# A change to a kernel

A Trainium2 kernel in raw Bass. Each change is traced through the code before it is run; then its result is given, and at the end why.

## The inputs

From the reference program:

~~~python
kernel_name = 'mk_adj_resnorm_d2_adj_r2_546a28'
_drawn_inputs = setup_inputs
def setup_inputs(seed: int=0):
    np.random.seed(seed)
    _w = jnp.asarray
    def _rec_inputs():
        import jax
        import jax.numpy as jnp
        _gk = jax.random.key(seed)
        x = -0.0004776 + 1.001 * jax.random.normal(jax.random.fold_in(_gk, 1), (1354, 512), jnp.float32)
        _a = jax.random.bernoulli(jax.random.fold_in(_gk, 2), 0.00295421, (1354, 1354))
        _a = jnp.logical_or(_a, jnp.eye(1354, dtype=bool))
        _af = _a.astype(jnp.float32)
        adj = _af
        return (x, adj)
    x, adj = _rec_inputs()
    def _L0_gnn_setup():
        import jax, jax.numpy as jnp
        import numpy as np
        N, H, E, HEADS = (1500, 512, 10000, 8)
        DK = H // HEADS
        key = jax.random.key(seed)
        k1, k2, k3, k4 = jax.random.split(key, 4)
        inst_feature = jax.random.normal(k1, (N, H), dtype=jnp.float32)
        rel_pair_index = jax.random.randint(k2, (E, 2), 0, N, dtype=jnp.int64)
        agg = jnp.zeros((N, N), dtype=jnp.float32)
        agg = agg.at[rel_pair_index[:, 0], rel_pair_index[:, 1]].set(1.0)
        agg = agg.at[jnp.arange(N), jnp.arange(N)].set(1.0)
        std = float(np.sqrt(2.0 / (H + DK)))
        Wq = jax.random.normal(k3, (H, H), dtype=jnp.float32) * std
        Wk = jax.random.normal(k4, (H, H), dtype=jnp.float32) * std
        bq = jnp.zeros((H,), dtype=jnp.float32)
        bk = jnp.zeros((H,), dtype=jnp.float32)
        return {'inst_feature': inst_feature, 'aggregator_matrix': agg, 'rel_pair_index': rel_pair_index, 'Wq': Wq, 'bq': bq, 'Wk': Wk, 'bk': bk}
    _L0_gnn_all = _L0_gnn_setup()
    _L0_gnn_in = {k: v for k, v in _L0_gnn_all.items() if k in ('rel_pair_index', 'Wq', 'bq', 'Wk', 'bk')}
    del _L0_gnn_all
    def _L1_gnn_setup():
        import jax, jax.numpy as jnp
        import numpy as np
        N = 4096
        IN_FEATURES = 512
        OUT_FEATURES = 512
        key = jax.random.key(seed)
        k_x, k_adj, k_w, k_b = jax.random.split(key, 4)
        x = jax.random.normal(k_x, (N, IN_FEATURES), dtype=jnp.float32)
        adj = jax.random.uniform(k_adj, (N, N), dtype=jnp.float32)
        stdv = 1.0 / np.sqrt(OUT_FEATURES)
        weight = jax.random.uniform(k_w, (IN_FEATURES, OUT_FEATURES), dtype=jnp.float32, minval=-stdv, maxval=stdv)
        bias = jax.random.uniform(k_b, (OUT_FEATURES,), dtype=jnp.float32, minval=-stdv, maxval=stdv)
        return {'x': x, 'adj': adj, 'weight': weight, 'bias': bias}
    _L1_gnn_all = _L1_gnn_setup()
    _L1_gnn_in = {k: v for k, v in _L1_gnn_all.items() if k in ('weight', 'bias')}
    del _L1_gnn_all
    return {'x': x, 'adj': adj, 'L0_gnn_rel_pair_index': _L0_gnn_in['rel_pair_index'], 'L0_gnn_Wq': _L0_gnn_in['Wq'], 'L0_gnn_bq': _L0_gnn_in['bq'], 'L0_gnn_Wk': _L0_gnn_in['Wk'], 'L0_gnn_bk': _L0_gnn_in['bk'], 'L1_gnn_weight': _L1_gnn_in['weight'], 'L1_gnn_bias': _L1_gnn_in['bias']}
def setup_inputs(seed=0):
    import zlib
    import numpy as np
    out = dict(_drawn_inputs(seed))
    spreads = {'L0_gnn_bq': (0.0, 2.0), 'L0_gnn_bk': (0.0, 2.0)}
    factors = {'L0_gnn_Wq': 40.394, 'L0_gnn_Wk': 46.139, 'L1_gnn_bias': 3.95}
    for name, (base, spread) in spreads.items():
        noise = np.random.default_rng([zlib.crc32(name.encode()), seed]).standard_normal(out[name].shape)
        drawn = base * np.exp(spread * noise) if base else spread * noise
        out[name] = jnp.asarray(drawn.astype(out[name].dtype))
    for name, factor in factors.items():
        out[name] = (out[name] * factor).astype(out[name].dtype)
    return out
~~~

## The kernel

This version passes the check below. Parts that the changes do not touch are left out, as marked.

~~~python
import numpy as np
import concourse.bass as bass
from concourse import mybir
from contextlib import ExitStack
N = 1354
H = 512
E = 10000
HEADS = 8
DK = H // HEADS
P = 128
T = (N + P - 1) // P
LAST = N - (T - 1) * P
NP = T * P
KF = H // P
EP = 125
EC = E // EP
SLOTS = 64
TOP = 8
LOOKED = 40
LEFT = EC - LOOKED
EB = 4
LOOKS = (LEFT + EB - 1) // EB
HOT_PARTS = 3
WORDS_BEFORE = {2: (2,), 3: (3, 4), 4: (5, 6), 5: (7,), 6: (8, 9), 7: (10,)}
FOLDS_AFTER = {0: (2,), 2: (3, 4), 3: (5, 6), 4: (7,), 5: (8, 9), 6: (10,)}
COEFS_AFTER = {1: (2, 3), 2: (3, 5), 3: (5, 7), 4: (7, 8), 5: (8, 10), 6: (10, 11)}
LOW_AFTER = {1: (0,), 2: (1,), 3: (2,), 4: (3, 4), 5: (5,), 6: (6,), 7: (7,), 8: (8,), 9: (9,)}
LOOKS_AFTER = {T - 4: range(0, 2), T - 3: range(2, 5), T - 2: range(5, 7)}
LOOKS_IN_SUMS = 7
LOOKS_IN_MIX = {1: 7, 3: 8, 5: 9}
BIAS_ROW = SLOTS - 1
EARLY = 3
SPANS = [(0, 512), (512, 1024), (1024, N)]
UNITS = KF * len(SPANS)
HALF = H // 2
BIASES = 2 * KF
OUTS = 6
STAGES = 3
RING = 8
YS = 4
GW = H + 2
XS = 64.0
WS = 256.0
TINY = float(np.float32(1e-7))
A0 = float(np.float32(np.exp(-1e-7)))
EPS = 1e-5
FAR = 4096.0
GONE = -1e30
def resnorm_graph(nc, x, adj, pairs, pairs_left, bq, bk, w1, b1, adj_t, wq_t, wk_t, adj_diag, out):
    f32, f16, i32 = mybir.dt.float32, mybir.dt.float16, mybir.dt.int32
    i16, u8 = mybir.dt.int16, mybir.dt.uint8
    ALU, ACT, AX = mybir.AluOpType, mybir.ActivationFunctionType, mybir.AxisListType
    width = [P] * (T - 1) + [LAST]
    with ExitStack() as ctx:
        def sb(name, shape, dt=f32):
            return ctx.enter_context(nc.sbuf_tensor(name, shape, dt))
        def sem(name):
            return ctx.enter_context(nc.semaphore(name))
        row_dram = nc.dram_tensor("row_dram", [LEFT * EP], f16, kind="Internal").ap()
        col_dram = nc.dram_tensor("col_dram", [LEFT * EP], u8, kind="Internal").ap()
        sums_dram = nc.dram_tensor("sums_dram", [NP, GW], f32, kind="Internal").ap()
        adjT_dram = nc.dram_tensor("adjT_dram", [NP, NP], f16, kind="Internal").ap()
        live_map = nc.dram_tensor("live_map", [N, N], f32, kind="Internal").ap()
# ... lines 64 to 93 left out
        ones16 = sb("ones16", [P, P], f16)
# ... lines 95 to 111 left out
        ed_idx = sb("ed_idx", [P, EC], i32)
        ed_key = sb("ed_key", [P, EC])
        ed_adj = sb("ed_adj", [P, LOOKED])
        ed_bit = sb("ed_bit", [P, EC], i32)
        ed_word = sb("ed_word", [P, LEFT], i32)
        ed_junk = sb("ed_junk", [P, EC])
        ed_cand = sb("ed_cand", [P, EC])
        hot = sb("hot", [P, LEFT * EP], f16)
        left_room = hot[0:LEFT, 0:12 * EP].bitcast(f32).rearrange("c (n p two) -> c n p two", n=3, two=2)
        left_i, left, left_n = left_room[:, 0].bitcast(i32), left_room[:, 1], left_room[:, 2].bitcast(i32)
        row16 = sb("row16", [LEFT, EP], f16)
        col8 = sb("col8", [LEFT, EP], u8)
        cols = sb("cols", [P, LEFT * EP], u8)
        top_key = sb("top_key", [P, TOP])
        top_i = sb("top_i", [P, 4, TOP], i32)
# ... lines 127 to 141 left out
        def take(n):
            nonlocal at
            at += n
            return raw[:, at - n:at]
        EXTRA = SLOTS + 3
# ... lines 147 to 167 left out
        d_s = sb("d_s", [P, 24])
        tr = [ctx.enter_context(nc.psum_tensor(f"tr{i}", [P, 512], f32)) for i in range(3)]
        tr16 = [b[:, :].bitcast(f16) for b in tr]
        acc = [ctx.enter_context(nc.psum_tensor(f"acc{i}", [P, 512], f32)) for i in range(5)]
        WORD, PRE, TOT, MANY, CMP = 0, EC, EC + TOP, EC + 2 * TOP, EC + 2 * TOP + 4
        edges_loaded, left_loaded, w1_loaded, wq_loaded, wk_loaded, bias_loaded = map(sem, ("edges_loaded", "left_loaded", "w1_loaded", "wq_loaded", "wk_loaded", "bias_loaded"))
        x_loaded = [sem(f"x_loaded{i}") for i in range(T)]
        adj_loaded = [sem(f"adj_loaded{i}") for i in range(RING)]
        diag_loaded, counts_stored, idx_ready, edges_looked_up = map(sem, ("diag_loaded", "counts_stored", "idx_ready", "edges_looked_up"))
        row_stored, col_stored, row_spread, col_spread = map(sem, ("row_stored", "col_stored", "row_spread", "col_spread"))
        adjT_stored = [sem(f"adjT_stored{i}") for i in range(2)]
        y_stored = [sem(f"y_stored{i}") for i in range(YS)]
        pad_zeroed, consts, slot_consts, late_consts, bit_eye_ready = map(sem, ("pad_zeroed", "consts", "slot_consts", "late_consts", "bit_eye_ready"))
        dve_step, pool_step, edges_split = map(sem, ("dve_step", "pool_step", "edges_split"))
        x_hi, x_lo, w1_hi, w1_lo = map(sem, ("x_hi", "x_lo", "w1_hi", "w1_lo"))
        adj_cast, words_done, words_folded, table_ready = map(sem, ("adj_cast", "words_done", "words_folded", "table_ready"))
        hot_ready, looked, picked, selected = map(sem, ("hot_ready", "looked", "picked", "selected"))
        sums_done, coefs_ready = map(sem, ("sums_done", "coefs_ready"))
        y_ready, stats_ready, x1_ready, x1_hi, x1_lo = map(sem, ("y_ready", "stats_ready", "x1_ready", "x1_hi", "x1_lo"))
# ... lines 187 to 204 left out
        def adj_room(t):
            n = t % RING
            if n < STAGES:
                return stage[:, n, :]
            if n < 2 * STAGES:
                return wraw[:, (n - STAGES) * NP:(n - STAGES + 1) * NP]
            return wT[:, :, :, :].rearrange("p n k o -> p (n k o)")[:, (n - 2 * STAGES) * NP:(n - 2 * STAGES + 1) * NP]
        def rows(ap2d, t):
            return ap2d[t * P:t * P + width[t], :]
        KEYS = 1
        KEY_TURNS = 5
        ROWS = KEYS + T * KEY_TURNS
        HEAD_TURNS = 4
        TAIL = 5 + HEADS * HEAD_TURNS
        ROW_TURNS = TAIL + 9
        HALVES = ROWS + T * ROW_TURNS
        MIX = HALVES + 1
        MIX_TURNS = 2
        FINISHED = MIX + KF * MIX_TURNS
        ROW_STEPS = 8 + HEADS * 11 + 3 + 3
        def overflow(eng):
            eng.wait_ge(count_ready, 1)
            return eng.If(eng.value_load(count_i[0:1, 0:1], min_val=0, max_val=E) > SLOTS)
        def general_sp(sp):
# ... lines 229 to 239 left out
            sp.wait_ge(turn, FINISHED)
        def general_pool(pool):
            pool.wait_ge(map_idx_ready, 1)
            pool.wait_ge(map_zeroed, 16 * T)
            for c in range(EC):
                nc.gpsimd.indirect_dma_start(
                    out=live_flat, out_offset=bass.IndirectOffsetOnAxis(ap=ed_idx[0:EP, c:c + 1], axis=0),
                    in_=ones[0:EP, 0:1], in_offset=None, bounds_check=N * N - 1, oob_is_err=False).then_inc(map_marked, 16)
                pool.wait_ge(map_marked, 16 * (c + 1))
            pool.wait_ge(turn, FINISHED)
        def general_pe(pe, base):
            mm = nc.tensor.matmul
# ... lines 252 to 304 left out
        def general_act(act):
            A = nc.scalar
# ... lines 307 to 336 left out
        def general_dve(dve):
            V = nc.vector
# ... lines 339 to 341 left out
            def step(ins):
                nonlocal k
                k += 1
                ins.then_inc(general_step, 1)
                dve.wait_ge(general_step, base + k)
# ... lines 347 to 351 left out
            step(V.tensor_tensor(pos_all, pos_all, ed_lin[0:EP], ALU.add))
            V.tensor_copy(ed_idx[0:EP], pos_all).then_inc(map_idx_ready, 1)
            V.memset(d_adj, 0.0).then_inc(map_clear, 1)
            V.memset(d_live, 0.0).then_inc(turn, 1)
            dve.wait_ge(general_in, 16 * T)
            done = k
            with dve.Fori(0, T) as t:
                at = KEYS + t * KEY_TURNS
                dve.wait_ge(turn, at)
                V.tensor_copy(d_x, x32[:, bass.ds(t, 1), :].rearrange("p o h -> p (o h)")).then_inc(turn, 1)
            s = d_s
            with dve.Fori(0, T) as t:
# ... lines 364 to 412 left out
                dve.wait_ge(turn, at + TAIL + 8)
                V.tensor_copy(x_sb[:, bass.ds(t, 1), :].rearrange("p o h -> p (o h)"), d_x1).then_inc(turn, 1)
                assert k == ROW_STEPS, k
            with dve.Fori(0, T) as t:
                base = done + T * ROW_STEPS + t * 2
                k = 0
                tile = x_sb[:, bass.ds(t, 1), :]
                step(V.tensor_scalar(x1s[:, 0, bass.ds(t, 1), :], tile, XS, None, ALU.mult))
                step(V.scalar_tensor_tensor(x1s[:, 1, bass.ds(t, 1), :], tile, XS, x1s[:, 0, bass.ds(t, 1), :],
                                            ALU.mult, ALU.subtract))
            V.memset(mix[:, :, :, N:NP], 0.0).then_inc(turn, 1)
            with dve.Fori(0, KF) as f:
# ... lines 425 to 428 left out
                for b, (i, j) in enumerate(SPANS):
                    high = mix[:, 0, bass.ds(f, 1), i:j].rearrange("p o i -> p (o i)")
                    low = mix[:, 1, bass.ds(f, 1), i:j].rearrange("p o i -> p (o i)")
                    step(V.tensor_scalar(high, acc[b][:, 0:j - i], 1.0 / XS, None, ALU.mult))
                    last = V.scalar_tensor_tensor(low, acc[b][:, 0:j - i], 1.0 / XS, high, ALU.mult, ALU.subtract)
                last.then_inc(turn, 1)
            dve.wait_ge(turn, FINISHED)
        def out_bank(t):
            return (acc[3], tr[1], acc[2], acc[4], acc[0], acc[1])[t % OUTS]
        def last_bank(half):
            return (out_bank(T - 1), tr[0])[half]
        def sum_bank(i):
            return (acc[0], acc[1], tr[2])[i % 3]
        def mix_bank(u):
            return acc[(2, 4, 0, 1)[u % 4]]
        def y4(t):
            return (y if t % 4 < 2 else xd)[:, t % 2, :]
        def edge_slice(n):
            return slice(n * EB * EP, min((n + 1) * EB, LEFT) * EP)
        @block.sync
        def _(sp):
            sp.dma_start(ed_i[0:EP], pairs.rearrange("(p c) two -> p c two", p=EP)).then_inc(edges_loaded, 16)
            def load_adj(t):
                if t >= RING:
                    sp.wait_ge(adj_cast, t - RING + 1)
                sp.dma_start(adj_room(t), adj_t[t]).then_inc(adj_loaded[t % RING], 16)
            def load_x(t):
                if t == T - 1:
                    sp.wait_ge(pad_zeroed, 1)
                sp.dma_start(x_sb[0:width[t], t, :], rows(x, t)).then_inc(x_loaded[t], 16)
            load_adj(0)
            for t in range(3):
                load_x(t)
            sp.dma_start(left_i, pairs_left).then_inc(left_loaded, 16)
            load_adj(1)
            for t in range(3, T):
                load_x(t)
            for t in range(2, T):
                load_adj(t)
            sp.wait_ge(edges_split, 2)
            sp.dma_start(row_dram.rearrange("(c p) -> c p", c=LEFT), row16[:]).then_inc(row_stored, 16)
            sp.dma_start(col_dram.rearrange("(c p) -> c p", c=LEFT), col8[:]).then_inc(col_stored, 16)
            sp.wait_ge(row_stored, 16)
            sp.dma_start(hot[:, :], row_dram.partition_broadcast(P)).then_inc(row_spread, 16)
            sp.wait_ge(col_stored, 16)
            sp.dma_start(cols[:, :], col_dram.partition_broadcast(P)).then_inc(col_spread, 16)
            sp.dma_start(bias_row[:, :], b1.rearrange("(o h) -> o h", o=1)).then_inc(bias_row_loaded, 16)
            for n, b in enumerate((bq, bk)):
                for k in range(KF):
                    sp.dma_start(bias_col[:, n, k:k + 1], b[k * P:(k + 1) * P].rearrange("(p o) -> p o", o=1)).then_inc(bias_loaded, 16)
            sp.wait_ge(adj_cast, T)
            sp.dma_start(w1_raw, w1.rearrange("(k p) o -> p k o", p=P)).then_inc(w1_loaded, 16)
            for k in range(T):
                if k >= 2:
                    sp.wait_ge(adjT_stored[k % 2], 16 * (k // 2))
                sp.dma_start(adjT_dram[k * P:(k + 1) * P, :], adjT[:, k, :]).then_inc(adjT_stored[k % 2], 16)
            sp.dma_start(wT[:, 0], wq_t.rearrange("(k p) o -> p k o", p=P)).then_inc(wq_loaded, 16)
            sp.dma_start(wT[:, 1], wk_t.rearrange("(k p) o -> p k o", p=P)).then_inc(wk_loaded, 16)
            sp.wait_ge(bias_split, 2)
            sp.dma_start(stackR[BIAS_ROW:BIAS_ROW + 1, :, :], bias_hl[:, :, :]).then_inc(biased, 16)
            with overflow(sp):
                general_sp(sp)
# ... lines 491 to 498 left out
        def _(pool):
            nc.gpsimd.memset(x_sb[64:P, T - 1, :], 0.0).then_inc(pad_zeroed, 1)
            pool.wait_ge(pad_zeroed, 1)
            nc.gpsimd.memset(eps[:], EPS).then_inc(consts, 1)
            nc.gpsimd.memset(ones16[:], 1.0).then_inc(pool_step, 1)
            nc.gpsimd.memset(ones[:], 1.0).then_inc(pool_step, 1)
            nc.gpsimd.memset(ident[:], 0.0).then_inc(pool_step, 1)
            pool.wait_ge(pool_step, 3)
            nc.gpsimd.affine_select(out=ident16[:], in_=ones16[:], compare_op=ALU.is_equal, fill=0.0,
                                    base=0, pattern=[[-1, P]], channel_multiplier=1).then_inc(consts, 1)
            for k in range(T):
                nc.gpsimd.memset(power[:, k:k + 1], float(2 ** k)).then_inc(consts, 1)
            nc.gpsimd.memset(bit_eye[:, :, P:P + 1], 1.0).then_inc(consts, 1)
            nc.gpsimd.iota(row_no[:], pattern=[[P, T]], base=0, channel_multiplier=1,
                           allow_small_or_imprecise_dtypes=True).then_inc(consts, 1)
            nc.gpsimd.affine_select(out=ident[:], in_=ident[:], compare_op=ALU.not_equal, fill=1.0,
                                    base=0, pattern=[[-1, P]], channel_multiplier=1).then_inc(slot_consts, 1)
            nc.gpsimd.affine_select(out=below16[:], in_=ones16[:], compare_op=ALU.is_gt, fill=0.0,
                                    base=0, pattern=[[1, P]], channel_multiplier=-1).then_inc(slot_consts, 1)
            nc.gpsimd.iota(slot_of[:].rearrange("p (a b) -> p a b", a=2), pattern=[[0, 2], [1, SLOTS]], base=0, channel_multiplier=0,
                           allow_small_or_imprecise_dtypes=True).then_inc(slot_consts, 1)
            pool.wait_ge(idx_ready, 1)
            for c in range(LOOKED):
                nc.gpsimd.indirect_dma_start(
                    out=ed_adj[0:EP, c:c + 1], out_offset=None, in_=adj_flat,
                    in_offset=bass.IndirectOffsetOnAxis(ap=ed_idx[0:EP, c:c + 1], axis=0)).then_inc(edges_looked_up, 16)
            nc.gpsimd.memset(earlier[:], 1.0).then_inc(late_consts, 1)
            pool.wait_ge(edges_looked_up, 16 * LOOKED)
            for half in range(2):
                pool.wait_ge(late_consts, 1 + half)
                part = earlier[64 * half:64 * half + 64, :]
                nc.gpsimd.affine_select(out=part, in_=part, compare_op=ALU.is_gt, fill=0.0,
                                        base=0, pattern=[[-1, SLOTS]], channel_multiplier=1).then_inc(late_consts, 1)
            pool.wait_ge(late_consts, 3)
            nc.gpsimd.iota(col_no[:], pattern=[[1, NP]], base=0, channel_multiplier=0,
                           allow_small_or_imprecise_dtypes=True).then_inc(late_consts, 1)
            nc.gpsimd.memset(stackL[0:64, :], 1.0).then_inc(ones_laid, 1)
            pool.wait_ge(top_ready, 1)
            for c in range(TOP):
                nc.gpsimd.indirect_dma_start(
                    out=found[0:EP, c:c + 1], out_offset=None, in_=adj_flat,
                    in_offset=bass.IndirectOffsetOnAxis(ap=top_i[0:EP, 3, c:c + 1], axis=0)).then_inc(top_found, 16)
            pool.wait_ge(slot_idx_ready, 1)
            nc.gpsimd.indirect_dma_start(
                out=xobj, out_offset=None, in_=x,
                in_offset=bass.IndirectOffsetOnAxis(ap=slot_i[:, 1:2], axis=0)).then_inc(xobj_in, 16)
            nc.gpsimd.indirect_dma_start(
                out=xsub, out_offset=None, in_=x,
                in_offset=bass.IndirectOffsetOnAxis(ap=slot_i[:, 0:1], axis=0)).then_inc(xsub_in, 16)
            pool.wait_ge(counts_stored, 16)
            for b in range(YS):
                pool.wait_ge(y_stored[b], 16 * len(range(b, T, YS)))
            nc.gpsimd.indirect_dma_start(
                out=gsub, out_offset=None, in_=sums_dram,
                in_offset=bass.IndirectOffsetOnAxis(ap=slot_i[:, 0:1], axis=0)).then_inc(gsub_in, 16)
            pool.wait_ge(ones_laid, 1)
            for b in range(2):
                pool.wait_ge(adjT_stored[b], 16 * len(range(b, T, 2)))
            nc.gpsimd.indirect_dma_start(
                out=stackL[0:BIAS_ROW, :], out_offset=None, in_=adjT_dram,
                in_offset=bass.IndirectOffsetOnAxis(ap=slot_i[0:BIAS_ROW, 0:1], axis=0)).then_inc(cols_in, 16)
            for rows_in in (xsub_in, xobj_in, cols_in, gsub_in):
                pool.wait_ge(rows_in, 16)
            with overflow(pool):
                general_pool(pool)
        @block.scalar
        def _(act):
            def cast_adj(t):
                act.wait_ge(adj_loaded[t % RING], 16 * (t // RING + 1))
                nc.scalar.copy(adjT[:, :, t * P:(t + 1) * P],
                               adj_room(t).rearrange("p (k i) -> p k i", k=T)).then_inc(adj_cast, 1)
            def root(s, floor):
                return nc.scalar.activation(s[:, 10:11], s[:, 7:8], ACT.Sqrt, bias=floor)
            def high_x(t):
                act.wait_ge(x_loaded[t], 16)
                nc.scalar.mul(xs[:, 0, t, :], x_sb[:, t, :], XS).then_inc(x_hi, 1)
# ... lines 575 to 577 left out
            act.wait_ge(consts, 2)
            for k in range(T):
                nc.scalar.mul(bit_eye[:, k, 0:P], ident16[:], float(2 ** k)).then_inc(bit_eye_ready, 1)
            cast_adj(0)
            for t in range(3):
                high_x(t)
            cast_adj(1)
            for t in range(3, T):
                high_x(t)
            cast_adj(2)
            cast_adj(3)
            for i in range(T):
                act.wait_ge(moments_ready, i + 1)
                act.wait_ge(coefs_ready, i + 1)
                root(st[:, i % 2], eps_row[:, i:i + 1]).then_inc(root_ready, 1)
                act.dma_start(sums_dram[i * P:(i + 1) * P, 0:H], y4(i)).then_inc(y_stored[i % YS], 16)
                for t in range(4 + 2 * i, min(6 + 2 * i, T)):
                    cast_adj(t)
                if i == T - 1:
                    act.dma_start(sums_dram.rearrange("(t p) c -> p t c", p=P)[:, :, H:GW], counts[:, :, :]).then_inc(counts_stored, 16)
                act.wait_ge(stats_ready, i + 1)
                nc.scalar.activation(x_sb[:, i, :], y4(i), ACT.Identity, bias=st[:, i % 2, 9:10],
                                     scale=st[:, i % 2, 8:9]).then_inc(x1_ready, 1)
                act.wait_ge(x1_ready, i + 1)
                nc.scalar.mul(x1s[:, 0, i, :], x_sb[:, i, :], XS).then_inc(x1_hi, 1)
            def mix_high(u):
                i, j = SPANS[u // KF]
                act.wait_ge(mix_done, u + 1)
                nc.scalar.mul(mix[:, 0, u % KF, i:j], mix_bank(u)[:, 0:j - i], 1.0 / XS).then_inc(mix_hi, 1)
# ... lines 607 to 642 left out
            for t in range(T):
                act.wait_ge(z_moments, t + 1)
                root(st[:, t % 2], eps[:]).then_inc(z_root, 1)
                act.wait_ge(z_stats, t + 1)
                part = y4(t) if t < T - 1 else y4(t)[:, 0:HALF]
                nc.scalar.activation(part, part, ACT.Identity, bias=st[:, t % 2, 9:10],
                                     scale=st[:, t % 2, 8:9]).then_inc(z_normed, 1)
        @block.vector
        def _(dve):
            steps = 0
            def step(ins):
                nonlocal steps
                steps += 1
                ins.then_inc(dve_step, 1)
                dve.wait_ge(dve_step, steps)
            V = nc.vector
# ... lines 659 to 668 left out
            step(V.tensor_tensor(lin, lin, ein, ALU.mult))
            V.tensor_copy(ed_idx[0:EP], lin).then_inc(idx_ready, 1)
            step(V.tensor_tensor(eok, e[:, :, 0], e[:, :, 1], ALU.not_equal))
            step(V.tensor_tensor(eok, eok, ein, ALU.mult))
            step(V.scalar_tensor_tensor(ed_key[0:EP], e[:, :, 0], 2048.0, e[:, :, 1], ALU.mult, ALU.add))
            step(V.scalar_tensor_tensor(ed_key[0:EP], ed_key[0:EP], 1.0, eok, ALU.add, ALU.mult))
            def split_left():
                dve.wait_ge(left_loaded, 16)
                step(V.tensor_copy(left, left_i))
                step(V.tensor_scalar(left_n.bitcast(f32), left, 0.0, float(N), ALU.is_lt, ALU.mult))
                step(V.tensor_tensor(left, left, left_n.bitcast(f32), ALU.add))
                step(V.tensor_copy(left_n, left))
                step(V.tensor_scalar(left_n, left_n, P - 1, None, ALU.bitwise_and))
                V.tensor_copy(row16[:], left_n[:, :, 0]).then_inc(edges_split, 1)
                V.tensor_copy(col8[:], left_n[:, :, 1]).then_inc(edges_split, 1)
            def edge_bits():
                whole, block_no = ed_n[0:EP, LOOKED:EC], ed_block[0:EP, LOOKED:EC]
                step(V.tensor_copy(whole, e[:, LOOKED:EC, 1]))
                step(V.tensor_scalar(block_no, whole, 7, 15, ALU.logical_shift_right, ALU.bitwise_and))
                step(V.tensor_scalar(block_no, block_no, 127, 1 << 23, ALU.add, ALU.mult))
                step(V.tensor_copy(ed_bit[0:EP, LOOKED:EC], block_no.bitcast(f32)))
            def split_x(t):
                dve.wait_ge(x_hi, t + 1)
                V.scalar_tensor_tensor(xs[:, 1, t, :], x_sb[:, t, :], XS, xs[:, 0, t, :],
                                       ALU.mult, ALU.subtract).then_inc(x_lo, 1)
            def fold(i):
                bank, new = tr[i % 2], fold_in[:, i % 2, :]
                dve.wait_ge(words_done, i + 1)
                V.scalar_tensor_tensor(counts[:, i, 0:1], bank[:, P:P + 1], XS, two_c0[:, i:i + 1], ALU.mult, ALU.add).then_inc(dve_step, 1)
                (V.scalar_tensor_tensor(folded[:] if i == 0 else new, ident16[:], diag_bit[:, i:i + 1], bank[:, 0:P], ALU.mult, ALU.add)
                 ).then_inc(words_folded, 1)
                if i:
                    dve.wait_ge(words_folded, i + 1)
                    V.tensor_tensor(folded[:], folded[:], new, ALU.bitwise_or).then_inc(dve_step, 1)
                nonlocal steps
                steps += 2 if i else 1
            def coefs(first, last):
                dve.wait_ge(dve_step, steps)
                col = slice(first, last)
                step(V.reciprocal(gain[:, col], counts[:, col, 0]))
                step(V.tensor_tensor(inv[:, col], gain[:, col], neg_c0[:, col], ALU.mult))
                step(V.tensor_scalar(inv[:, col], inv[:, col], 1.0, None, ALU.add))
                V.scalar_tensor_tensor(eps_row[:, col], inv[:, col], EPS, inv[:, col], ALU.mult, ALU.mult).then_inc(coefs_ready, last - first)
            def moments(s, v):
                step(V.bn_stats(s[:, 0:6], v))
                return V.bn_aggr(s[:, 6:8], s[:, 0:6])
            def scale_shift(s):
                step(V.reciprocal(s[:, 8:9], s[:, 10:11]))
                return V.tensor_scalar(s[:, 9:10], s[:, 6:7], -1.0, s[:, 8:9], ALU.mult, ALU.mult)
            def hot_part(n):
                a, b = LEFT * EP * n // HOT_PARTS, LEFT * EP * (n + 1) // HOT_PARTS
                dve.wait_ge(row_spread, 16)
                V.tensor_scalar(hot[:, a:b], hot[:, a:b], row_no[:, 0:1], None, ALU.is_equal).then_inc(hot_ready, 1)
            def pick(n):
                dve.wait_ge(looked, n + 1)
                dve.wait_ge(col_spread, 16)
                part, bank = edge_slice(n), tr[n % 2]
                V.scalar_tensor_tensor(hot[:, part], cols[:, part], row_no[:, 0:1], bank[:, 0:part.stop - part.start],
                                       ALU.is_equal, ALU.mult).then_inc(picked, 1)
            def mix_low(u):
                i, j = SPANS[u // KF]
                dve.wait_ge(mix_hi, u + 1)
                V.scalar_tensor_tensor(mix[:, 1, u % KF, i:j], mix_bank(u)[:, 0:j - i], 1.0 / XS, mix[:, 0, u % KF, i:j],
                                       ALU.mult, ALU.subtract).then_inc(mix_lo, 1)
# ... lines 733 to 751 left out
            def add_sums(i):
                dve.wait_ge(sums_done, i + 1)
                dve.wait_ge(coefs_ready, i + 1)
                if i >= YS:
                    dve.wait_ge(x1_ready, i - YS + 1)
                    dve.wait_ge(y_stored[i % YS], 16 * (i // YS))
                V.scalar_tensor_tensor(y4(i), sum_bank(i)[:, :], gain[:, i:i + 1], x_sb[:, i, :],
                                       ALU.mult, ALU.add).then_inc(y_ready, 1)
                dve.wait_ge(y_ready, i + 1)
                if i >= 2:
                    dve.wait_ge(x1_ready, i - 1)
                moments(st[:, i % 2], y4(i)).then_inc(moments_ready, 1)
            def scale_shift_of(i):
                dve.wait_ge(root_ready, i + 1)
                scale_shift(st[:, i % 2]).then_inc(stats_ready, 1)
            def low_x1(i):
                dve.wait_ge(x1_hi, i + 1)
                V.scalar_tensor_tensor(x1s[:, 1, i, :], x_sb[:, i, :], XS, x1s[:, 0, i, :],
                                       ALU.mult, ALU.subtract).then_inc(x1_lo, 1)
            for i in range(T):
                add_sums(i)
                for t in FOLDS_AFTER.get(i, ()):
                    fold(t)
                if i in COEFS_AFTER:
                    coefs(*COEFS_AFTER[i])
                if i < 4:
                    for t in LOW_AFTER.get(i, ()):
                        low_x1(t)
                if i == T - 1:
                    pick(LOOKS_IN_SUMS)
                scale_shift_of(i)
                if 3 <= i < 3 + HOT_PARTS:
                    hot_part(i - 3)
                if T - 1 in FOLDS_AFTER.get(i, ()):
                    dve.wait_ge(dve_step, steps)
                    V.tensor_copy(table[:], folded[:]).then_inc(table_ready, 1)
                for n in LOOKS_AFTER.get(i, ()):
                    pick(n)
                if i >= 4:
                    for t in LOW_AFTER.get(i, ()):
                        low_x1(t)
            for n in range(LOOKS_IN_SUMS + 1, LOOKS):
                pick(n)
            low_x1(T - 1)
            V.memset(mix[:, :, :, N:NP], 0.0)
            dve.wait_ge(slot_consts, 3)
            step(V.tensor_copy(slot_no[:, :, :], slot_of[:, :].unsqueeze(2).broadcast_to([P, P, TOP])))
            word, bit, cand, ekey = ed_word[0:EP], ed_bit[0:EP, LOOKED:EC], ed_cand[0:EP], ed_key[0:EP]
            best, ti, got = top_key[0:EP], top_i[0:EP], found[0:EP]
            dve.wait_ge(selected, 1)
            step(V.tensor_copy(word, acc[3][0:EP, WORD:WORD + LEFT]))
            step(V.tensor_tensor(word, word, bit, ALU.bitwise_and))
            step(V.scalar_tensor_tensor(cand[:, LOOKED:EC], word, 0.0, ekey[:, LOOKED:EC], ALU.is_gt, ALU.mult))
            dve.wait_ge(edges_looked_up, 16 * LOOKED)
            step(V.scalar_tensor_tensor(cand[:, 0:LOOKED], ed_adj[0:EP], 1.0, ekey[:, 0:LOOKED], ALU.is_equal, ALU.mult))
            step(V.max(best, cand))
            step(V.tensor_copy(ti[:, 0], best))
            step(V.tensor_scalar(ti[:, 1], ti[:, 0], 11, None, ALU.logical_shift_right))
            step(V.tensor_scalar(ti[:, 2], ti[:, 0], 2047, None, ALU.bitwise_and))
            V.tensor_copy(top3[0:EP, :, 0], ti[:, 1]).then_inc(dve_step, 1)
            V.tensor_scalar(top3[0:EP, :, 1], ti[:, 2], -1.0, None, ALU.add).then_inc(dve_step, 1)
            V.memset(top3[0:EP, :, 2], 1.0).then_inc(dve_step, 1)
            steps += 3
# ... lines 815 to 830 left out
            dve.wait_ge(numbered, 1)
            tot = acc[3][:, TOT:TOT + TOP]
            step(V.tensor_tensor_scan(seen[:], ones[:, 0:TOP], tot, 0.0, ALU.mult, ALU.add))
            step(V.tensor_tensor(pos[:, 0], seen[:], tot, ALU.subtract))
            step(V.tensor_tensor(pos[:, 1], pos[:, 0], acc[3][:, PRE:PRE + TOP], ALU.add))
            step(V.tensor_tensor(pos16[0:EP], pos[0:EP, 1], pos[0:EP, 2], ALU.add))
            V.tensor_tensor(onehot[0:EP].rearrange("p (f c) -> p f c", f=P), pos16[0:EP].unsqueeze(1).broadcast_to([EP, P, TOP]),
                            slot_no[0:EP], ALU.is_equal).then_inc(onehot_ready, 1)
            dve.wait_ge(compacted, 1)
            step(V.tensor_copy(slot[:, 0:3], acc[3][:, CMP:CMP + 3]))
            V.tensor_copy(slot_i[:], slot[:, 0:2]).then_inc(slot_idx_ready, 1)
            step(V.scalar_tensor_tensor(total[:], acc[3][:, MANY:MANY + 1], 2.0 * SLOTS, seen[:, TOP - 1:TOP], ALU.mult, ALU.add))
            V.tensor_scalar(count_i[:], total[:], float(E), None, ALU.min).then_inc(count_ready, 1)
            step(V.tensor_scalar(fits, total[:], float(SLOTS), None, ALU.is_le))
            sub, key, valid = slot[:, 3:4], slot[:, 4:5], slot[:, 2:3]
# ... lines 846 to 969 left out
            def finish_stats(t):
                dve.wait_ge(z_root, t + 1)
                scale_shift(st[:, t % 2]).then_inc(z_stats, 1)
# ... lines 973 to 1003 left out
        def _(pe):
            mm = nc.tensor.matmul
            def keep_warm(n):
                for _ in range(n):
                    mm(tr[2][:, 0:P], ones16[:], ones16[:], start=True, stop=True)
            def words(t):
                pe.wait_ge(adj_cast, t + 1)
                if t >= 2:
                    pe.wait_ge(words_folded, t - 1)
                for k in range(T):
                    last = mm(tr[t % 2][:, 0:P + 1], adjT[:, k, t * P:(t + 1) * P], bit_eye[:, k, :], start=(k == 0), stop=(k == T - 1))
                last.then_inc(words_done, 1)
            def sum_neighbours(i, ks):
                for k in ks:
                    if i == 0:
                        pe.wait_ge(x_lo, k + 1)
                    for half in range(2):
                        last = mm(sum_bank(i)[:, :], adjT[0:width[k], k, i * P:(i + 1) * P], xs[0:width[k], half, k, :],
                                  start=(k == 0 and half == 0), stop=(k == T - 1 and half == 1))
                    if k == T - 1:
                        last.then_inc(sums_done, 1)
            def look(n):
                part = edge_slice(n)
                if n == 0:
                    pe.wait_ge(words_folded, T)
                    pe.wait_ge(table_ready, 1)
                pe.wait_ge(hot_ready, -(-part.stop * HOT_PARTS // (LEFT * EP)))
                if n >= 2:
                    pe.wait_ge(picked, n - 1)
                mm(tr[n % 2][:, 0:part.stop - part.start], table[:], hot[:, part], start=True, stop=True).then_inc(looked, 1)
            pe.wait_ge(consts, 4 + T)
            keep_warm(40)
            pe.wait_ge(bit_eye_ready, T)
            words(0)
            sum_neighbours(0, range(0, 3))
            words(1)
            sum_neighbours(1, range(0, 3))
            sum_neighbours(0, range(3, 6))
            sum_neighbours(1, range(3, 6))
            sum_neighbours(0, range(6, 9))
            sum_neighbours(1, range(6, 9))
            sum_neighbours(0, range(9, T))
            sum_neighbours(1, range(9, T))
            for i in range(2, T):
                for t in WORDS_BEFORE.get(i, ()):
                    words(t)
                if i >= 3:
                    pe.wait_ge(y_ready, i - 2)
                sum_neighbours(i, range(T))
                for n in LOOKS_AFTER.get(i, ()):
                    look(n)
            def mix_rows(first, last):
                for n in range(first, last):
                    u, k = divmod(n, T)
                    i, j = SPANS[u // KF]
                    f = u % KF
                    if k == 0 and 2 <= u < 4:
                        pe.wait_ge(y_ready, T - 3 + u)
                    elif k == 0 and u >= 4:
                        pe.wait_ge(mix_lo, u - 3)
                    if u == 0:
                        pe.wait_ge(x1_lo, k + 1)
                    for half in range(2):
                        ins = mm(mix_bank(u)[:, 0:j - i], x1s[0:width[k], half, k, f * P:(f + 1) * P], adjT[0:width[k], k, i:j],
                                 start=(k == 0 and half == 0), stop=(k == T - 1 and half == 1))
                    if k == T - 1:
                        ins.then_inc(mix_done, 1)
            def select(n):
                pe.wait_ge(picked, n + 1)
                for c in range(n * EB, min((n + 1) * EB, LEFT)):
                    last = mm(acc[3][0:EP, WORD + c:WORD + c + 1], hot[:, c * EP:(c + 1) * EP], ones16[:, 0:1], start=True, stop=True)
                if n == LOOKS - 1:
                    last.then_inc(selected, 1)
            for n in range(9):
                mix_rows(n, n + 1)
                if n in LOOKS_IN_MIX:
                    look(LOOKS_IN_MIX[n])
            for n in range(LOOKS_IN_SUMS):
                select(n)
            mix_rows(11, 12)
            for n in range(LOOKS_IN_SUMS, LOOKS):
                select(n)
            mix_rows(12, 13)
            mix_rows(13, 20)
            mix_rows(9, 11)
            mix_rows(20, 54)
            pe.wait_ge(flags_ready, 1)
            mm(acc[3][:, PRE:PRE + TOP], below16[0:EP, :], flag[0:EP, :], start=True, stop=True)
            mm(acc[3][:, MANY:MANY + 1], ones16[0:EP, :], many16[0:EP, :], start=True, stop=True)
            mm(acc[3][:, TOT:TOT + TOP], ones16[0:EP, :], flag[0:EP, :], start=True, stop=True).then_inc(numbered, 1)
            mix_rows(54, 61)
            pe.wait_ge(onehot_ready, 1)
            for c in range(TOP):
                last = mm(acc[3][:, CMP:CMP + 3], onehot[0:EP, c:P * TOP:TOP], top3[0:EP, c, :], start=(c == 0), stop=(c == TOP - 1))
            last.then_inc(compacted, 1)
            mix_rows(61, 66)
            pe.wait_ge(spread_ready, 1)
            mm(tr[0][:, 0:192], ones[0:64, :], spread[0:64, 0:192], start=True, stop=True).then_inc(subs_spread, 1)
            mix_rows(66, 73)
            pe.wait_ge(xobj_in, 16)
            for k in range(KF):
                last = nc.tensor.transpose(tr[2][:, k * SLOTS:(k + 1) * SLOTS], xobj[0:64, k * P:(k + 1) * P], ident[0:64, 0:64])
            last.then_inc(xobj_T, 1)
            mix_rows(73, 76)
            pe.wait_ge(xsub_in, 16)
            for k in range(KF):
                last = nc.tensor.transpose(tr[1][:, k * SLOTS:(k + 1) * SLOTS], xsub[0:64, k * P:(k + 1) * P], ident[0:64, 0:64])
            last.then_inc(xsub_T, 1)
            mix_rows(76, 77)
            def project(bank, n, rows_T):
                for o in range(KF):
                    for k in range(KF):
                        last = mm(bank[:, o * SLOTS:(o + 1) * SLOTS], wT[:, n, k, o * P:(o + 1) * P],
                                  rows_T[:, k * SLOTS:(k + 1) * SLOTS], start=(k == 0), stop=(k == KF - 1))
                return last
# ... lines 1119 to 1123 left out
            project(tr[1], 0, xsT).then_inc(q_done, 1)
            mix_rows(77, 81)
            pe.wait_ge(qk_read, 1)
            for k in range(KF):
                last = mm(tr[2][:, 2 * k:2 * k + 2], qk[:, k].rearrange("p two g -> p (two g)"), head_of, start=True, stop=True)
            last.then_inc(dots_done, 1)
            mix_rows(81, 85)
            pe.wait_ge(scores_ready, 1)
            mm(tr[1][:, :], ones[0:64, :], spread[0:64, :], start=True, stop=True).then_inc(scores_spread, 1)
            mm(tr[2][:, HEADS:HEADS + 1], same[0:64, :], small[0:64, 3:4], start=True, stop=True).then_inc(live_done, 1)
            mix_rows(85, 98)
            pe.wait_ge(shares_ready, 1)
            mm(tr[2][:, :], vsame[0:64, :], xobj[0:64, :], start=True, stop=True).then_inc(mixed, 1)
            mix_rows(98, 112)
            pe.wait_ge(change_ready, 1)
            for k in range(KF):
                last = nc.tensor.transpose(tr[0][:, k * SLOTS:(k + 1) * SLOTS], dx1[0:64, k * P:(k + 1) * P], ident[0:64, 0:64])
            last.then_inc(change_T, 1)
            mix_rows(112, 117)
            pe.wait_ge(dT_lo, 1)
            pe.wait_ge(w1_lo, 1)
            for k in range(KF):
                for n, (a, b) in enumerate(((0, 0), (0, 1), (1, 0))):
                    last = mm(tr[2][0:64, :], dT[:, a, k * SLOTS:(k + 1) * SLOTS], whl[:, b, k, :],
                              start=(k == 0 and n == 0), stop=(k == KF - 1 and n == 2))
            last.then_inc(dS_done, 1)
            mix_rows(117, UNITS * T)
            def base(bank, t, columns):
                for k in range(KF):
                    for n, (a, b) in enumerate(((0, 0), (0, 1), (1, 0))):
                        last = mm(bank, mix[:, a, k, t * P:(t + 1) * P], whl[:, b, k, columns], start=(k == 0 and n == 0), stop=False)
                return last
            def correct(bank, t, columns):
                if t == 0:
                    pe.wait_ge(cols_in, 16)
                    pe.wait_ge(low_ready, 1)
                    pe.wait_ge(right_hi, 2)
                    pe.wait_ge(right_lo, 2)
                    pe.wait_ge(biased, 16)
                for half in range(2):
                    last = mm(bank, stackL[:, t * P:(t + 1) * P], stackR[:, half, columns], start=False, stop=(half == 1))
                last.then_inc(out_done, 1)
# ... lines 1166 to 1184 left out
_INS = ['x', 'adj', 'L0_gnn_rel_pair_index', 'pairs_left', 'L0_gnn_bq', 'L0_gnn_bk', 'L1_gnn_weight', 'L1_gnn_bias', 'adj_T', 'L0_gnn_Wq_T', 'L0_gnn_Wk_T', 'adj_diag']
def lay_out(inputs):
    laid = dict(inputs)
    adj = np.asarray(inputs["adj"])
    padded = np.zeros((NP, NP), adj.dtype)
    padded[:N, :N] = adj
    laid["adj_T"] = padded.reshape(T, P, T, P).transpose(0, 3, 2, 1).reshape(T, P, NP)
    pairs = np.asarray(inputs["L0_gnn_rel_pair_index"])
    laid["pairs_left"] = pairs.reshape(EP, EC, 2)[:, LOOKED:].transpose(1, 0, 2)
    laid["adj_diag"] = np.diagonal(padded).reshape(T, P).T
    for name in ("L0_gnn_Wq", "L0_gnn_Wk"):
        laid[name + "_T"] = np.asarray(inputs[name]).T
    return laid
def kernel(**inputs):
# ... lines 1199 to 1205 left out
    for name in _INS:
        a = _np.ascontiguousarray(inputs[name])
        arrays[f"in_{name}"] = a
        args.append(nc.dram_tensor(f"in_{name}", a.shape, _mybir.dt.from_np(a.dtype), kind="ExternalInput").ap())
    args.append(nc.dram_tensor("out_0", (N, H), _mybir.dt.float32, kind="ExternalOutput").ap())
# ... lines 1211 to 1214 left out
~~~

## The check

Each version is built for the chip and then run in the instruction-level simulator with its race detector on. The run must end, and the outputs must be finite and agree with the reference within bounds. A version can fail by a data race, a semaphore race, a deadlock, NaN or inf, wrong values, a read of memory that it has not written, or a refusal by the build. The simulator fills memory that was never written with NaN and refuses most reads of bytes that still belong to an earlier tile. The race detector takes semaphore waits and drains, with what follows from them, as order. Queue order serves between TensorE's matmuls and transposes, except in the row-tile case below; on another engine it does not order a compute instruction's write after an earlier compute instruction's read, whatever the distance. It also counts as data races, when nothing orders them, two engines on one PSUM bank and 32-partition quadrant, reads included; two matmuls from different row tiles of one tiling mode into one bank and quadrant; and two Pool instructions in which different Q7 cores both read or both write the same 16 partitions, the cores being counted from each operand's start partition. A wait on an engine's compute instruction covers its earlier compute instructions. Most reads of SBUF or PSUM bytes last written under another tensor's name are refused, padding included.

## Change 1, to the kernel above

~~~diff
--- before.py
+++ after.py
@@ -21,13 +21,15 @@
 EB = 4
 LOOKS = (LEFT + EB - 1) // EB
 HOT_PARTS = 3
-WORDS_BEFORE = {2: (2,), 3: (3, 4), 4: (5, 6), 5: (7,), 6: (8, 9), 7: (10,)}
-FOLDS_AFTER = {0: (2,), 2: (3, 4), 3: (5, 6), 4: (7,), 5: (8, 9), 6: (10,)}
-COEFS_AFTER = {1: (2, 3), 2: (3, 5), 3: (5, 7), 4: (7, 8), 5: (8, 10), 6: (10, 11)}
-LOW_AFTER = {1: (0,), 2: (1,), 3: (2,), 4: (3, 4), 5: (5,), 6: (6,), 7: (7,), 8: (8,), 9: (9,)}
-LOOKS_AFTER = {T - 4: range(0, 2), T - 3: range(2, 5), T - 2: range(5, 7)}
-LOOKS_IN_SUMS = 7
-LOOKS_IN_MIX = {1: 7, 3: 8, 5: 9}
+WORDS_BEFORE = {2: (2,), 3: (3, 4), 4: (5, 6), 5: (7, 8), 6: (9, 10)}
+FOLDS_AFTER = {0: (2,), 2: (3, 4), 3: (5, 6), 4: (7, 8), 5: (9, 10)}
+COEFS_AFTER = {1: (2, 3), 2: (3, 5), 3: (5, 7), 4: (7, 9), 5: (9, 11)}
+MIDDLE = 6
+LOOKS_WITHIN = {T - 4: (0, 1), T - 3: (2, 3), T - 2: (4, 5), T - 1: (6, 7)}
+LOOKS_IN_MIX = {2: 8, 4: 9}
+SELECTS_IN_SUMS = 6
+SELECTS_IN_MIX = {6: (6, 7)}
+LOOKED_FIRST = LOOKED - 2
 BIAS_ROW = SLOTS - 1
 EARLY = 3
 SPANS = [(0, 512), (512, 1024), (1024, N)]
@@ -465,19 +467,13 @@
                 load_x(t)
             for t in range(2, T):
                 load_adj(t)
-            sp.wait_ge(edges_split, 2)
-            sp.dma_start(row_dram.rearrange("(c p) -> c p", c=LEFT), row16[:]).then_inc(row_stored, 16)
-            sp.dma_start(col_dram.rearrange("(c p) -> c p", c=LEFT), col8[:]).then_inc(col_stored, 16)
-            sp.wait_ge(row_stored, 16)
-            sp.dma_start(hot[:, :], row_dram.partition_broadcast(P)).then_inc(row_spread, 16)
-            sp.wait_ge(col_stored, 16)
-            sp.dma_start(cols[:, :], col_dram.partition_broadcast(P)).then_inc(col_spread, 16)
             sp.dma_start(bias_row[:, :], b1.rearrange("(o h) -> o h", o=1)).then_inc(bias_row_loaded, 16)
             for n, b in enumerate((bq, bk)):
                 for k in range(KF):
                     sp.dma_start(bias_col[:, n, k:k + 1], b[k * P:(k + 1) * P].rearrange("(p o) -> p o", o=1)).then_inc(bias_loaded, 16)
             sp.wait_ge(adj_cast, T)
             sp.dma_start(w1_raw, w1.rearrange("(k p) o -> p k o", p=P)).then_inc(w1_loaded, 16)
+            sp.wait_ge(edges_looked_up, 16 * LOOKED_FIRST)
             for k in range(T):
                 if k >= 2:
                     sp.wait_ge(adjT_stored[k % 2], 16 * (k // 2))
@@ -584,6 +580,9 @@
             cast_adj(1)
             for t in range(3, T):
                 high_x(t)
+            act.wait_ge(edges_split, 2)
+            act.dma_start(row_dram.rearrange("(c p) -> c p", c=LEFT), row16[:]).then_inc(row_stored, 16)
+            act.dma_start(col_dram.rearrange("(c p) -> c p", c=LEFT), col8[:]).then_inc(col_stored, 16)
             cast_adj(2)
             cast_adj(3)
             for i in range(T):
@@ -591,6 +590,11 @@
                 act.wait_ge(coefs_ready, i + 1)
                 root(st[:, i % 2], eps_row[:, i:i + 1]).then_inc(root_ready, 1)
                 act.dma_start(sums_dram[i * P:(i + 1) * P, 0:H], y4(i)).then_inc(y_stored[i % YS], 16)
+                if i == 1:
+                    act.wait_ge(row_stored, 16)
+                    act.dma_start(hot[:, :], row_dram.partition_broadcast(P)).then_inc(row_spread, 16)
+                    act.wait_ge(col_stored, 16)
+                    act.dma_start(cols[:, :], col_dram.partition_broadcast(P)).then_inc(col_spread, 16)
                 for t in range(4 + 2 * i, min(6 + 2 * i, T)):
                     cast_adj(t)
                 if i == T - 1:
@@ -774,24 +778,20 @@
                     fold(t)
                 if i in COEFS_AFTER:
                     coefs(*COEFS_AFTER[i])
-                if i < 4:
-                    for t in LOW_AFTER.get(i, ()):
-                        low_x1(t)
                 if i == T - 1:
-                    pick(LOOKS_IN_SUMS)
+                    for n in LOOKS_IN_MIX.values():
+                        pick(n)
+                if i >= 1 and i < T - 1:
+                    low_x1(i - 1)
                 scale_shift_of(i)
                 if 3 <= i < 3 + HOT_PARTS:
                     hot_part(i - 3)
                 if T - 1 in FOLDS_AFTER.get(i, ()):
                     dve.wait_ge(dve_step, steps)
                     V.tensor_copy(table[:], folded[:]).then_inc(table_ready, 1)
-                for n in LOOKS_AFTER.get(i, ()):
+                for n in LOOKS_WITHIN.get(i + 1, ()):
                     pick(n)
-                if i >= 4:
-                    for t in LOW_AFTER.get(i, ()):
-                        low_x1(t)
-            for n in range(LOOKS_IN_SUMS + 1, LOOKS):
-                pick(n)
+            low_x1(T - 2)
             low_x1(T - 1)
             V.memset(mix[:, :, :, N:NP], 0.0)
             dve.wait_ge(slot_consts, 3)
@@ -1031,6 +1031,12 @@
                 if n >= 2:
                     pe.wait_ge(picked, n - 1)
                 mm(tr[n % 2][:, 0:part.stop - part.start], table[:], hot[:, part], start=True, stop=True).then_inc(looked, 1)
+            def select(n):
+                pe.wait_ge(picked, n + 1)
+                for c in range(n * EB, min((n + 1) * EB, LEFT)):
+                    last = mm(acc[3][0:EP, WORD + c:WORD + c + 1], hot[:, c * EP:(c + 1) * EP], ones16[:, 0:1], start=True, stop=True)
+                if n == LOOKS - 1:
+                    last.then_inc(selected, 1)
             pe.wait_ge(consts, 4 + T)
             keep_warm(40)
             pe.wait_ge(bit_eye_ready, T)
@@ -1049,9 +1055,13 @@
                     words(t)
                 if i >= 3:
                     pe.wait_ge(y_ready, i - 2)
-                sum_neighbours(i, range(T))
-                for n in LOOKS_AFTER.get(i, ()):
+                sum_neighbours(i, range(MIDDLE))
+                for n in LOOKS_WITHIN.get(i, ()):
                     look(n)
+                if i == T - 1:
+                    for n in range(SELECTS_IN_SUMS):
+                        select(n)
+                sum_neighbours(i, range(MIDDLE, T))
             def mix_rows(first, last):
                 for n in range(first, last):
                     u, k = divmod(n, T)
@@ -1068,22 +1078,15 @@
                                  start=(k == 0 and half == 0), stop=(k == T - 1 and half == 1))
                     if k == T - 1:
                         ins.then_inc(mix_done, 1)
-            def select(n):
-                pe.wait_ge(picked, n + 1)
-                for c in range(n * EB, min((n + 1) * EB, LEFT)):
-                    last = mm(acc[3][0:EP, WORD + c:WORD + c + 1], hot[:, c * EP:(c + 1) * EP], ones16[:, 0:1], start=True, stop=True)
-                if n == LOOKS - 1:
-                    last.then_inc(selected, 1)
             for n in range(9):
                 mix_rows(n, n + 1)
                 if n in LOOKS_IN_MIX:
                     look(LOOKS_IN_MIX[n])
-            for n in range(LOOKS_IN_SUMS):
-                select(n)
-            mix_rows(11, 12)
-            for n in range(LOOKS_IN_SUMS, LOOKS):
-                select(n)
-            mix_rows(12, 13)
+                for m in SELECTS_IN_MIX.get(n, ()):
+                    select(m)
+            select(8)
+            select(9)
+            mix_rows(11, 13)
             mix_rows(13, 20)
             mix_rows(9, 11)
             mix_rows(20, 54)
~~~

### Trace

1. The hunks in order.
 - Constants: `WORDS_BEFORE`, `FOLDS_AFTER` and `COEFS_AFTER` are retimed. `LOW_AFTER`, `LOOKS_AFTER` and `LOOKS_IN_SUMS` go. `MIDDLE`, `LOOKS_WITHIN`, `SELECTS_*` and `LOOKED_FIRST` arrive.
 - Sync queue: the row16/col8 stores and the `hot`/`cols` spreads leave. `sp.wait_ge(edges_looked_up, 16 * LOOKED_FIRST)` is added before the `adjT_dram` stores.
 - Scalar queue: the two stores follow `high_x`, and the two spreads sit in trip i == 1.
 - Vector loop: places of `low_x1` and `pick` change.
 - Tensor queue: `select` is defined earlier. Looks run inside `sum_neighbours`, and selects into acc[3] come earlier.

2. Numbers: T = 11, last width 74, EC = 80, LOOKED = 40, LEFT = 40, LOOKS = 10, EP = 125, `LOOKED_FIRST` = 38.

3. Can words and folds deadlock? `words(t)` waits `words_folded >= t-1`.
 - PE i=5: words(7) needs 6 and words(8) needs 7. Folds 5 and 6 are in Vector trip 3, which needs sums_done 4, already issued.
 - PE i=6: words(9) needs 8 and words(10) needs 9. Folds 7 and 8 are in Vector trip 4, fed by sum 4 and by words 7 and 8 of PE i=5.
 - Vector trip 5 folds 9 and 10, fed by PE i=6 before its y_ready wait.
 - Casts: words(8) needs adj_cast 9, from Scalar trip 2. Words(10) needs 11, from trip 3, which needs moments_ready 4 and coefs_ready 4. `coefs(3,5)` in Vector trip 2 brings coefs_ready to 5.
 No cycle appears.

4. Are coefficients there in time? Totals after Vector trips 1 to 5 are 3, 5, 7, 9 and 11. `add_sums(5)` needs 6 and has 7. `add_sums(7)` needs 8 and has 9. `add_sums(10)` needs 11 and has 11. Folds 7, 8 and 9, 10 precede `coefs(7, 9)` and `coefs(9, 11)` in their trips, and `coefs` waits on dve_step first. Closed.

5. Row and column spreads. The stores wait `edges_split` 2, which covers the last reads of `left_n` inside `hot`. The edges_split wait follows every `high_x` and cast 0 and 1. `split_left` itself needs only left_loaded. Its call site is in lines left out. The printed prologue work (`split_x`, words 0 and 1, sums 0) needs no cast beyond 1. The spreads wait row_stored and col_stored at 16 each, so the DRAM reads follow the writes. The `hot` overwrite follows the row16 store and both splits. `hot_part(0)` at trip 3 waits row_spread 16. Scalar trip 1 needs moments_ready 2 and coefs_ready 2, so the spread is not behind the thing it feeds.

6. Looks and picks.
 - `look(0)` at PE i=7 waits words_folded 11, table_ready 1 and hot_ready 1. All come from Vector trips 3 to 5; sums 5 and 6 are issued.
 - PE i=8: look(2) needs picked 1 and look(3) needs 2, from the end of Vector trip 6.
 - PE i=10: look(6) needs picked 5 and look(7) needs 6, from the end of trip 8 with sums_done 9. `select(0..5)` needs picked at most 6.
 - Vector trip 10 has `pick(8)` and `pick(9)`, needing looked 9 and 10. PE issues look(8) after mix row 2, needing picked 7, and look(9) after row 4, needing picked 8. Both come from trip 9.
 - select(6), select(7) follow mix row 6 with picked 7 and 8. select(8) and select(9) need 9 and 10. The last raises `selected`.
 No cycle.

7. Does a look or select break an open accumulation? Sums at i=7..10 are in acc[1], tr[2], acc[0], acc[1]. Looks write tr[0] and tr[1], and selects write acc[3]. The Trainium skill (PSUM) says a group's first matmul clears bits only over its own bank and quadrants, so the open sums keep theirs. Mix unit 0 is in acc[2] and unit 1 in acc[4]. The halves with MIDDLE = 6 run k 0..5 and 6..10, start at k=0 and stop at k=10. Bank reuse of tr by looks follows words_folded 11 and then `picked`.

8. Is x1_lo in time? `low_x1(i-1)` runs in trips 1..9, giving tiles 0..8, then 9 and 10 after the loop. Mix rows 0..8 need x1_lo up to 9. Each low waits x1_hi i, produced by Scalar trip i-1 after stats_ready i, which Vector already gave. Rows (11, 20) touch k 0..8 of unit 1. Rows (9, 11) wait 10 and 11 and come before row 20. Fine.

9. Question: which increments meet the new Sync wait, 16 * 38 = 608? Pool issues, with no wait in the loop, `for c in range(LOOKED): nc.gpsimd.indirect_dma_start(... ed_adj[0:EP, c:c + 1] ...).then_inc(edges_looked_up, 16)`. That is 40 transfers on one semaphore, final value 640. Nothing holds back transfers 38 and 39 until 0..37 have landed. Each adds its 16 in pieces from independent DMA engines.

10. Does queue order make 608 mean "the first 38"? The Trainium skill's DMA page says nothing orders transfers across the 16 engines, and that with two in flight on one semaphore, later completions fill the count of an earlier one. So 608 can be reached by transfers 0..37, or with parts of 38 and 39 in place of missing parts of others. The wait can be met by different sets of increments. The other uses of this semaphore, on Pool and Vector, wait 16 * 40, the full total, which only all of them can meet.

11. Is any other partial DMA count of this kind printed? `adjT_stored[k % 2]` waits 16 * (k // 2) before reissuing, so one transfer per semaphore is in flight. `adj_loaded` refills only after adj_cast, and `map_marked` waits after each issue. `y_stored` allows no second transfer before the wait in `add_sums`. Each of those counts has one meaning; 608 does not.

12. Does the wait's purpose excuse it? The `adjT_dram` stores that follow read `adjT`, protected by adj_cast 11, and touch nothing the lookups write. So no data race or wrong value follows: it only paces traffic. The ambiguity of the wait remains whatever is guarded. It cannot hang either: Pool's lookups need only idx_ready.

13. Weighing. Schedules, banks, spreads and x1 splits close. The one fault is the partial wait at 608 on a semaphore with 40 unordered transfers in flight, present on every schedule. The forecast is a semaphore race, the doubt being whether the detector takes one Pool queue's transfers as ordered.

Verdict before the run: it fails with a semaphore race (chance of passing: 20 in 100).

### Result

The version failed with a semaphore race.

~~~text
SemaphoreRace: SP (I-92) waits for semaphore $128 edges_looked_up >= 608, which can be met by Pool (I-247) (incremented it to 16), Pool (I-250) (incremented it to 32), Pool (I-253) (incremented it to 48), Pool (I-256) (incremented it to 64), Pool (I-259) (incremented it to 80), Pool (I-262) (incremented it to 96), Pool (I-265) (incremented it to 112), Pool (I-268) (incremented it to 128), Pool (I-271) (incremented it to 144), Pool (I-274) (incremented it to 160), Pool (I-277) (incremented it to 176), Pool (I-280) (incremented it to 192), Pool (I-283) (incremented it to 208), Pool (I-286) (incremented it to 224), Pool (I-289) (incremented it to 240), Pool (I-292) (incremented it to 256), Pool (I-295) (incremented it to 272), Pool (I-298) (incremented it to 288), Pool (I-301) (incremented it to 304), Pool (I-304) (incremented it to 320), Pool (I-307) (incremented it to 336), Pool (I-310) (
~~~

## Trying a fix

Steps 9 and 10 found it. SP (I-92) is the wait for 608 = 16 * 38; the Pool entries, I-247 onward and cut at I-310, are lookups adding to `edges_looked_up`. A repair must order lookups 38 and 39 after the first 38; only the Pool loop can do that and keep `LOOKED_FIRST`.

~~~diff
--- before.py
+++ after.py
@@ -516,4 +516,6 @@
             pool.wait_ge(idx_ready, 1)
             for c in range(LOOKED):
+                if c == LOOKED_FIRST:
+                    pool.wait_ge(edges_looked_up, 16 * LOOKED_FIRST)
                 nc.gpsimd.indirect_dma_start(
                     out=ed_adj[0:EP, c:c + 1], out_offset=None, in_=adj_flat,
~~~

When Pool waits for 608, only 38 lookups have been issued, so all of them must land. Lookups 38 and 39 then come after every increment that the Sync wait counts, and 608 has one meaning there too. The full waits still see 640. Pool waits only on its own transfers, so no cycle arises. The remaining risk is a second fault in the moved looks, picks or spreads that this message hid. Chance of passing: 88 in 100.

The patched version passed the check.

The run confirms that the semaphore race is gone and that no second fault shows in the simulator; the patched version was not run on a chip. The patch cures the fault. "must order" is too strong: a semaphore of their own for lookups 38 and 39, with the full waits asking for both counts, would also give 608 one meaning. The overlap of those two with the first 38 is given up, and `earlier`'s memset queues behind the new wait.

## Why change 1 failed

A count on a DMA semaphore stands for particular transfers only if no others can add to it before the counted ones have all landed, or if all have to. This follows from the message and agrees with the Trainium skill's DMA page. Before the change, every printed wait on `edges_looked_up` asked for `16 * LOOKED`, which only all increments meet.

On a chip the early wait would likely do no harm (not run). It only delays the `adjT_dram` stores, which read `adjT` behind `adj_cast`, and what is behind them on the Sync queue. The readers of `ed_adj` wait for 640.

The trace in hindsight. The forecast was right. Steps 9 and 10 decided it. Step 4 is false in two counts. "`add_sums(5)` needs 6 and has 7": trip 4 has already run `coefs(7, 9)`, so it has 9. "`add_sums(7)` needs 8 and has 9": trip 5 has run `coefs(9, 11)`, so it has 11. Both requirements are still met. The result settles step 13's doubt: the detector does not take one Pool queue's transfers as completing in order. Step 5 left the call site of `split_left` open, since it lies in left-out lines; the patched version keeps the moved stores and passes. The trace named no second fault, and the run of the patched version showed none.

To carry over. When a change adds a wait on a DMA semaphore for less than its full total, check whether further transfers on that semaphore can be in flight before the wait is met and before the counted ones have all landed. If they can, the partial count does not identify the first ones, even when they come from one queue. Transfers issued only after the counted ones have landed, as in the patched version, do no harm.
